# A change to a kernel

A Trainium2 kernel in Tile for eight cores. Each change is traced through the code before it is run; then its result is given, and at the end why.

## The inputs

From the reference program:

~~~python
kernel_name = 'mk_adaln_d1_jaxref_r8_32950c'
~~~

The reference program's inputs, by name, type and shape, before any split over the cores:

~~~text
L0_attn_x: bfloat16 [8, 512, 128]
L0_attn_w_q: bfloat16 [8, 8, 16]
L0_attn_w_k: bfloat16 [8, 8, 16]
L0_attn_w_v: bfloat16 [8, 8, 16]
L0_ffn_gate_w: bfloat16 [128, 32]
L0_ffn_shared_gate_w: bfloat16 [128, 256]
L0_ffn_shared_up_w: bfloat16 [128, 256]
L0_ffn_shared_down_w: bfloat16 [256, 128]
L0_ffn_routed_gate_w: bfloat16 [32, 128, 256]
L0_ffn_routed_up_w: bfloat16 [32, 128, 256]
L0_ffn_routed_down_w: bfloat16 [32, 256, 128]
L0_c: bfloat16 [8, 128]
L0_wmod: bfloat16 [128, 768]
~~~

## The kernel

This version passes the check below. Parts that the changes do not touch are left out, as marked.

~~~python
import contextlib
import itertools
import ml_dtypes
import numpy as np
from concourse import bass, mybir
from concourse.kernels.custom_comms.operand import DstId, remote_transfer
from concourse.libnrt import (
    TRN2_NUM_CORES_PER_NODE,
    PhysicalAddress,
    get_dma_mask_from_physical,
    logical_to_physical_core_id,
)
F32 = mybir.dt.float32
BF16 = mybir.dt.bfloat16
F16 = mybir.dt.float16
ALU = mybir.AluOpType
ACT = mybir.ActivationFunctionType
AX = mybir.AxisListType
GROUPS = [list(range(8))]
T, D, E, FF, NT = 512, 128, 32, 256, 4
C = 32
CAP = C
NX = 2
XB = 1024
CS = C + 1
OFF = 2048
NG = E * C // 128
NODE = TRN2_NUM_CORES_PER_NODE
ALL = ("core_a", "core_b", "hbm")
def input_shard_spec():
    return {"L0_attn_x": (ALL, None, None), "L0_c": (ALL, None)}
PIECES = [(0, range(1, 2)), (0, range(2, 4)), (1, range(1, 2)), (0, range(4, 8)), (1, range(2, 4)), (1, range(4, 8))]
def _phys(arm, rank):
    first = arm.logical - arm.logical % 8
    return logical_to_physical_core_id(first % NODE + rank, arm.node_id_4 & 1, trn_type="TRN2")
def _rank0(arm):
    return arm.pa.phys - arm.pa.phys % 8 + _phys(arm, 0) % 8
def _arrivals(arm, ranks):
    chip = arm.pa.phys - arm.pa.phys % 8
    return sum(get_dma_mask_from_physical(chip + _phys(arm, r) % 8, _rank0(arm)).bit_count() for r in ranks)
def _pack(parts):
    cols, spans, at = [], {}, 0
    for name, a in parts:
        raw = np.ascontiguousarray(a).view(np.uint16).reshape(128, -1)
        spans[name] = (at, at + raw.shape[1])
        at += raw.shape[1]
        cols.append(raw)
    return np.concatenate(cols, axis=1).view(ml_dtypes.bfloat16), spans
# ... lines 49 to 73 left out
    slots = (es[:, None] * CS + np.arange(C)[None, :]).reshape(-1) - OFF
# ... lines 75 to 100 left out
def kernel(tc, ins, outs):
    nc = tc.nc
    V, A, P, S, G = nc.vector, nc.scalar, nc.tensor, nc.sync, nc.gpsimd
# ... lines 104 to 114 left out
    ):
        turn_of = itertools.count()
        def big(shape, dt, name, k=None):
            return PS.tile(shape, dt, name=name, tag=f"big{next(turn_of) % 3 if k is None else k}", bufs=1)
        sm = lambda shape, dt, name: PS.tile(shape, dt, name=name, tag="sm", bufs=2)
        A.preload_act_table_set("natural_log_exp_and_others")
        onesb = K.tile([128, 128], BF16, name="onesb")
        G.memset(onesb[:], 1.0)
        eps = K.tile([128, 1], F32, name="eps")
        G.memset(eps[:], 1e-5)
        past = K.tile([128, 1], F32, name="past")
        G.memset(past[:], 0.0)
        every = [K.tile([128, len(PIECES[n][1]), NT * D // 2], BF16, name=f"every{n}") for n in range(len(PIECES))]
        for e in every:
            G.memset(e[:], 0.0)
        vhs = [K.tile([128, 2, 129], F16, name=f"vh{h}") for h in range(2)]
        for h in range(2):
            G.memset(vhs[h][:, :, 128:129], 1.0)
        x_sb = K.tile([128, NT, D], BF16, name="x_sb")
        S.dma_start(out=x_sb[:], in_=x[0].rearrange("(i p) d -> p i d", p=128))
        c_col = K.tile([128, 1], BF16, name="c_col")
        with nc.allow_non_contiguous_dma("column"):
            S.dma_start(out=c_col[:], in_=c[:, :].rearrange("o d -> d o"))
        wsm = K.tile([8, 3, 128], BF16, name="wsm")
        for n, nm in enumerate("qkv"):
            S.dma_start(out=wsm[:, n, :], in_=ins["L0_attn_w_" + nm][:, :, :].rearrange("q d h -> q (d h)"))
        wmod = K.tile([128, 6 * D], BF16, name="wmod")
        S.dma_start(out=wmod[:], in_=ins["L0_wmod"][:, :])
        cat = K.tile([128, ca_np.shape[1]], BF16, name="cat")
        S.dma_start(out=cat[:], in_=ca_d[:, :])
        rope = K.tile([128, 2, 2, 256], F32, name="rope")
        for h in range(2):
            S.dma_start(out=rope[:, h, :, :], in_=rope_d[h])
        cbt = K.tile([128, cb_np.shape[1]], BF16, name="cbt")
        S.dma_start(out=cbt[:], in_=cb_d[:, :])
        gatew = K.tile([128, E], BF16, name="gatew")
        S.dma_start(out=gatew[:], in_=ins["L0_ffn_gate_w"][:, :])
        cxt = K.tile([128, cx_np.shape[1]], BF16, name="cxt")
        S.dma_start(out=cxt[:], in_=cx_d[:, :])
        sgu = K.tile([128, 2, FF], BF16, name="sgu")
        S.dma_start(out=sgu[:, 0, :], in_=ins["L0_ffn_shared_gate_w"][:, :])
        S.dma_start(out=sgu[:, 1, :], in_=ins["L0_ffn_shared_up_w"][:, :])
        sdn = K.tile([128, 2, D], BF16, name="sdn")
        S.dma_start(out=sdn[:], in_=ins["L0_ffn_shared_down_w"][:, :].rearrange("(j p) d -> p j d", p=128))
        wgu, wdn = [], []
        for g in range(NG):
            gu = K.tile([128, 4, 2, FF], BF16, name=f"wgu{g}")
            dn = K.tile([128, 4, 2, D], BF16, name=f"wdn{g}")
            es = slice(4 * g, 4 * g + 4)
            S.dma_start(out=gu[:, :, 0, :], in_=ins["L0_ffn_routed_gate_w"][es].rearrange("e h f -> h e f"))
            S.dma_start(out=gu[:, :, 1, :], in_=ins["L0_ffn_routed_up_w"][es].rearrange("e h f -> h e f"))
            S.dma_start(out=dn[:], in_=ins["L0_ffn_routed_down_w"][es].rearrange("e (j p) d -> p e j d", j=2))
            wgu.append(gu)
            wdn.append(dn)
        def view(t, spans, name, dt=BF16):
            lo, hi = spans[name]
            ap = t[:, lo:hi]
            return ap if dt == BF16 else ap.bitcast(dt)
        identf, identb, ident16 = view(cat, ca_s, "identf", F32), view(cat, ca_s, "identb"), view(cat, ca_s, "ident16", F16)
        blk, sel = view(cat, ca_s, "blk"), view(cat, ca_s, "sel")
        maskb, tri = view(cbt, cb_s, "mask"), view(cbt, cb_s, "tri")
        cen, e33, iotac = view(cbt, cb_s, "cen", F32), view(cbt, cb_s, "e33", F32), view(cbt, cb_s, "iotac", F32)
        iota_s, ones16 = view(cbt, cb_s, "iotas", F16), view(cbt, cb_s, "ones16", F16)
        ranks_r, ranks_c, before = view(cxt, cx_s, "ranks", F16), view(cxt, cx_s, "ranksc", F32), view(cxt, cx_s, "before", F32)
        ecol, units = view(cxt, cx_s, "ecol", F32), view(cxt, cx_s, "units", F32)
        ALL4 = {mybir.EngineType.PE, mybir.EngineType.DVE, mybir.EngineType.Activation, mybir.EngineType.Pool}
        def moments(src, i, mv):
            st = W.tile([128, 6], F32, name="st")
            V.bn_stats(st[:], src)
            V.bn_aggr(mv[:, i, :], st[:])
        def rstd(out_, var, n):
            lv = W.tile([128, n], F32, name="lv", tag="lv", padded_shape=[128, 2])
            A.activation(lv[:], var, ACT.Ln, bias=eps[:])
            A.activation(out_, lv[:], ACT.Exp, scale=-0.5)
        mv1 = K.tile([128, NT, 2], F32, name="mv1")
        rs1 = K.tile([128, NT], F32, name="rs1")
        ec = K.tile([128, 1], F32, name="ec")
        sg1 = K.tile([128, 1], F32, name="sg1")
        schl = K.tile([128, 2], BF16, name="schl")
        mcol = K.tile([128, 6], F32, name="mcol")
        wb = K.tile([128, 5, 128], BF16, name="wb")
        gcol = K.tile([128, 2], F32, name="gcol")
        rope_t, qT, kT, vhi, vlo = {}, {}, {}, [], []
        t1s = {}
        def affine_in(tp):
            hT = W.tile([128, 256], F32, name="hT")
            A.activation(hT[:], tp[:], ACT.Identity, bias=mcol[:, 0:1], scale=mcol[:, 1:2])
            hh = W.tile([128, 256], BF16, name="hh")
            V.tensor_copy(hh[:], hT[:])
            hl = W.tile([128, 256], BF16, name="hl")
            return hh, hl, hT
        def affine_low(hh, hl, hT):
            V.tensor_tensor(hl[:], hT[:], hh[:], ALU.subtract)
        def project(n, h, hh, hl, _):
            pj = big([128, 2, 256], F32, "pj")
            for s in range(2):
                P.matmul(pj[:, s, :], wb[:, 2 * n + s, :], hh[:], start=True, stop=False)
                P.matmul(pj[:, s, :], wb[:, 2 * n + s, :], hl[:], start=False, stop=True)
            rope_t[n, h] = pj
        def rotate_mul(n, h):
            t1s[n, h] = W.tile([128, 2, 256], F32, name="t1")
            V.tensor_tensor(t1s[n, h][:], rope_t[n, h][:], rope[:, h, :, :], ALU.mult)
        def rotate_add(n, h):
            qt = K.tile([128, 256], F32, name=f"qk{n}{h}")
            (V if n else G).tensor_tensor(qt[:], t1s[n, h][:, 0, :], t1s[n, h][:, 1, :], ALU.add)
            (qT, kT)[n][h] = qt
        def rotate(n, h):
            rotate_mul(n, h)
            rotate_add(n, h)
        def values(hh, hl, _):
            vp = sm([128, 2, 128], F32, "vp")
            for k in range(2):
                ts = slice(128 * k, 128 * k + 128)
                P.matmul(vp[:, k, :], hh[:, ts], wb[:, 4, :], start=True, stop=False)
                P.matmul(vp[:, k, :], hl[:, ts], wb[:, 4, :], start=False, stop=True)
            return vp
        def values_out(h, vp):
            v32 = W.tile([128, 2, 128], F32, name="v32")
            V.tensor_tensor(v32[:], vp[:], ga_r[:].unsqueeze(1).broadcast_to([128, 2, 128]), ALU.mult)
            vh = vhs[h]
            A.copy(vh[:, :, 0:128], v32[:])
            vl = K.tile([128, 2, 128], F16, name=f"vl{h}")
            G.tensor_tensor(vl[:], v32[:], vh[:, :, 0:128], ALU.subtract)
            for k in range(2):
                vhi.append(vh[:, k, :])
                vlo.append(vl[:, k, :])
        def column_pair(col, name):
            c2 = K.tile([128, 2], BF16, name=name + "_c")
            G.tensor_copy(c2[:, 0:1], col)
            G.tensor_tensor(c2[:, 1:2], col, c2[:, 0:1], ALU.subtract)
            cf = K.tile([128, 2], F32, name=name + "_f")
            G.tensor_copy(cf[:], c2[:])
            return cf
        def row_of(cf, name):
            dg = K.tile([128, 2, 128], BF16, name=name + "_d")
            for h in range(2):
                A.mul(dg[:, h, :], identb, cf[:, h : h + 1])
            return dg
        def row_end(dg, name, r_ps):
            for h in range(2):
                P.matmul(r_ps, onesb[:], dg[:, h, :], start=(h == 0), stop=(h == 1))
            r = K.tile([128, 128], F32, name=name)
            A.copy(r[:], r_ps)
            return r
        misc = PS.tile([128, 512], F32, name="misc", tag="xs1", bufs=1)
        idle = PS.tile([128, 512], F32, name="idle", tag="xs0", bufs=1)
        def warm(n, cols=512):
            for _ in range(n):
                P.matmul(idle[:, 0:cols], onesb[:], onesb[:].unsqueeze(1).broadcast_to([128, cols // 128, 128]), start=True, stop=True)
        order = contextlib.ExitStack()
        order.enter_context(tc.manual_schedule(engines=ALL4))
        warm(10)
        A.activation(ec[:], c_col[:], ACT.Exp, scale=-1.0)
        st = [W.tile([128, 6], F32, name="st") for _ in range(NT)]
# ... lines 269 to 272 left out
        aggr(0)
        V.tensor_scalar(ec[:], ec[:], 1.0, None, ALU.add)
        stats(2)
        aggr(1)
        rstd(rs1[:, 0:2], mv1[:, 0:2, 1], 2)
        V.reciprocal(sg1[:], ec[:])
        stats(3)
        aggr(2)
# ... lines 281 to 283 left out
        V.scalar_tensor_tensor(schl[:, 1:2], sg1[:], c_col[:], schl[:, 0:1], ALU.mult, ALU.subtract)
        tp0 = sm([128, 256], F32, "tp")
        tp1 = sm([128, 256], F32, "tp")
        xn = K.tile([128, NT, D], F32, name="xn")
        def xnorm(i, tp):
            V.tensor_scalar(xn[:, i, :], x_sb[:, i, :], mv1[:, i, 0:1], rs1[:, i : i + 1], ALU.subtract, ALU.mult)
            P.transpose(tp[:, 128 * (i % 2) : 128 * (i % 2) + 128], xn[:, i, :], identf)
        wx_ps = big([128, 3, 128], F32, "wx_ps")
        P.matmul(wx_ps[:], sel[0:8, :], wsm[:], start=True, stop=True)
        mcol_ps = big([128, 6], F32, "mcol_ps")
        for i in range(6):
            plus1 = i % 3 == 1
            for h in range(2):
                P.matmul(mcol_ps[:, i : i + 1], wmod[:, 128 * i : 128 * i + 128], schl[:, h : h + 1], start=(h == 0), stop=(h == 1 and not plus1))
            if plus1:
                P.matmul(mcol_ps[:, i : i + 1], identb, onesb[:, 0:1], start=False, stop=True)
        xnorm(0, tp0)
        xnorm(1, tp0)
# ... lines 302 to 306 left out
        for s in range(2):
            G.tensor_copy(dst[:, :, :, s : s + 1], src[:, :, :, 1 - s : 2 - s])
        warm(3)
        xnorm(2, tp1)
        xnorm(3, tp1)
        m = mcol[:, 2:6:3]
        sgn = K.tile([128, 2], F32, name="sgn")
        ab = K.tile([128, 2], F32, name="ab")
        ga_c = K.tile([128, 2], BF16, name="ga_c")
        ga_f = K.tile([128, 2], F32, name="ga_f")
# ... lines 317 to 319 left out
        affine_low(*hid0)
        V.tensor_scalar(ab[:], ab[:], 0.25, None, ALU.max)
        V.tensor_tensor(wb[:, 4, :], wx_ps[:, 2, :], blk, ALU.mult)
        warm(1)
        project(0, 0, *hid0)
        hid1 = affine_in(tp1)
        V.scalar_tensor_tensor(gcol[:], sgn[:], -1.0, ab[:], ALU.add, ALU.mult)
        affine_low(*hid1)
        V.tensor_copy(ga_c[:, 0:1], gcol[:, 0:1])
        project(1, 0, *hid0)
        rotate(0, 0)
        V.tensor_tensor(ga_c[:, 1:2], gcol[:, 0:1], ga_c[:, 0:1], ALU.subtract)
        rotate_mul(1, 0)
        V.tensor_copy(ga_f[:], ga_c[:])
        rotate_add(1, 0)
        ga_d = row_of(ga_f, "ga_r")
        project(0, 1, *hid1)
        project(1, 1, *hid1)
        vp0 = values(*hid0)
        ga_r = row_end(ga_d, "ga_r", misc[:, 320:448])
        gw32 = K.tile([128, E], F32, name="gw32")
        g1 = K.tile([128, E], F32, name="g1")
        sb32 = K.tile([128, 128], F32, name="sb32")
        g20 = K.tile([128, 2, E], F32, name="g20")
        scb = K.tile([128, 2, 128], BF16, name="scb")
        mrow = K.tile([128, 2, 128], F32, name="mrow")
        sb_r, cb_r = mrow[:, 0, :], mrow[:, 1, :]
        def router():
            g2_ps = misc[:, 0:64].rearrange("p (n e) -> p n e", n=2)
            P.matmul(g2_ps[:, 0, :], cen, g1[:], start=True, stop=True)
            P.matmul(g2_ps[:, 1, :], sb32[:], gw32[:], start=True, stop=True)
            A.copy(g20[:], g2_ps)
        def ln2_rows():
            mrow_ps = misc[:, 64:320]
            for h in range(2):
                P.matmul(mrow_ps, scb[:, h, :], wmod[:, 384:640], start=(h == 0), stop=False)
            P.matmul(mrow_ps[:, 128:256], identb, onesb[:], start=False, stop=True)
            A.copy(mrow[:], mrow_ps.rearrange("p (a d) -> p a d", a=2))
        mv2 = K.tile([128, NT, 2], F32, name="mv2")
        rs2 = K.tile([128, NT], F32, name="rs2")
        x1b = K.tile([128, T], BF16, name="x1b")
        h2 = K.tile([128, NT, D], BF16, name="h2")
        hTb = K.tile([128, T], BF16, name="hTb")
        slot = K.tile([128, NT], F32, name="slot")
        score = K.tile([128, NT], F32, name="score")
        oh = K.tile([128, NT, E], BF16, name="oh")
        dgs = K.tile([128, NT, 128], F16, name="dgs")
        xs_ps = [PS.tile([128, 512], F32, name=f"xs_ps{h}", tag=f"xs{h}", bufs=1) for h in range(2)]
        before_silu = []
        sts = {}
        sps, nms, rls, lgss, lmaxs, ess, wss, nmrs = ({} for _ in range(8))
        pes, pTs, yts, zts, x1s, x1Ts, hts, pgs = ({} for _ in range(8))
        def scores(i):
            n = i + 1
            q = qT[i // 2][:, 128 * (i % 2) : 128 * (i % 2) + 128]
            sp = big([128, n * 128], F32, "sp")
            for j in range(0, n, 2):
                w = min(2, n - j) * 128
                last = j + 2 >= n
                P.matmul(sp[:, 128 * j : 128 * j + w], q, kT[j // 2][:, 0:w], start=True, stop=not last)
            P.matmul(sp[:, 128 * i : 128 * n], identb, maskb, start=False, stop=True)
            sps[i] = sp
        def row_max(i):
            nms[i] = W.tile([128, 1], F32, name="nm")
            V.reduce_max(nms[i][:], sps[i][:], axis=AX.X, negate=True)
        def expo(i):
            pe = W.tile([128, (i + 1) * 128], F16, name="pe", tag="pe", padded_shape=[128, 512])
            before_silu.append(A.activation(pe[:], sps[i][:], ACT.Exp, bias=nms[i][:]))
            pes[i] = pe
        def turn_p(i):
            n = i + 1
            if i < 3:
                pt_ps = PS.tile([128, n * 128], F16, name="pt_ps", tag="acc", bufs=1)
            else:
                pt_ps = big([128, n * 128], F16, "pt_ps", 1)
            for j in range(n):
                P.transpose(pt_ps[:, 128 * j : 128 * j + 128], pes[i][:, 128 * j : 128 * j + 128], ident16)
            sps[i] = pt_ps
        def turned_p(i):
            pTs[i] = W.tile([128, (i + 1) * 128], F16, name="pT", tag="pT", padded_shape=[128, 512])
            A.copy(pTs[i][:], sps[i][:])
        def attend(i):
            n, pr, k = i + 1, i // 2, i % 2
            if pr not in yts:
                yts[pr] = sm([128, 2, 129], F32, "yt")
            yt = yts[pr]
            for j in range(n):
                pj = pTs[i][:, 128 * j : 128 * j + 128]
                P.matmul(yt[:, k, :], pj, vhi[j], start=(j == 0), stop=False)
                P.matmul(yt[:, k, 0:128], pj, vlo[j], start=False, stop=(j == n - 1))
        def residual(pr):
            yt = yts[pr]
            zt = zts[pr] = big([128, 512], F32, "zt", 2) if pr else sm([128, 512], F32, "zt")
            rl = W.tile([128, 2], F32, name="rl")
            V.reciprocal(rl[:], yt[:, :, 128])
            x1 = x1s[pr] = W.tile([128, 2, D], F32, name="x1")
            for k in range(2):
                V.scalar_tensor_tensor(x1[:, k, :], yt[:, k, 0:128], rl[:, k : k + 1], x_sb[:, 2 * pr + k, :], ALU.mult, ALU.add)
                P.transpose(zt[:, 128 * k : 128 * k + 128], x1[:, k, :], identf)
        def stats2(pr, k):
            st = sts[pr, k] = W.tile([128, 6], F32, name="st")
            V.bn_stats(st[:], x1s[pr][:, k, :])
        def aggr2(pr, k):
            V.bn_aggr(mv2[:, 2 * pr + k, :], sts[pr, k][:])
        def rstd2(pr):
            rstd(rs2[:, 2 * pr : 2 * pr + 2], mv2[:, 2 * pr : 2 * pr + 2, 1], 2)
        def x1_turned(pr):
            x1Ts[pr] = W.tile([128, 256], F32, name="x1T")
            A.copy(x1Ts[pr][:], zts[pr][:, 0:256])
        def norm_bias(pr):
            ps = slice(2 * pr, 2 * pr + 2)
            nmrs[pr] = W.tile([128, 2], F32, name="nmr")
            V.scalar_tensor_tensor(nmrs[pr][:], mv2[:, ps, 0], -1.0, rs2[:, ps], ALU.mult, ALU.mult)
        def normed(i):
            pr, k = i // 2, i % 2
            ht = W.tile([128, D], BF16, name="ht")
            A.activation(ht[:], x1s[pr][:, k, :], ACT.Identity, bias=nmrs[pr][:, k : k + 1], scale=rs2[:, i : i + 1])
            hm = W.tile([128, D], F32, name="hm")
            G.tensor_tensor(hm[:], ht[:], cb_r, ALU.mult)
            G.tensor_tensor(h2[:, i, :], hm[:], sb_r, ALU.add)
        def logits_mm(pr):
            for k in range(2):
                P.matmul(zts[pr][:, 256 + 32 * k : 288 + 32 * k], x1Ts[pr][:, 128 * k : 128 * k + 128], g20[:, 0, :], start=True, stop=True)
        def logits(pr):
            lgs = lgss[pr] = W.tile([128, 2, E], F32, name="lgs")
            for k in range(2):
                lg = zts[pr][:, 256 + 32 * k : 288 + 32 * k]
                V.scalar_tensor_tensor(lgs[:, k, :], lg, rs2[:, 2 * pr + k : 2 * pr + k + 1], g20[:, 1, :], ALU.mult, ALU.add)
        def logit_max(pr):
            lmaxs[pr] = W.tile([128, 2], F32, name="lmax")
            V.tensor_reduce(lmaxs[pr][:], lgss[pr][:], AX.X, ALU.max)
        def chosen(pr):
            V.tensor_tensor(oh[:, 2 * pr : 2 * pr + 2, :], lgss[pr][:], lmaxs[pr][:].unsqueeze(2).broadcast_to([128, 2, E]), ALU.is_equal)
        def score_exp(pr):
            ess[pr] = W.tile([128, 2], F32, name="es_")
            before_silu.append(A.activation(ess[pr][:], lmaxs[pr][:], ACT.Exp, scale=-1.0))
        def score_add(pr):
            V.tensor_scalar(ess[pr][:], ess[pr][:], 1.0, None, ALU.add)
        def score_end(pr):
            V.reciprocal(score[:, 2 * pr : 2 * pr + 2], ess[pr][:])
        def ranks(pr):
            cum, ps = zts[pr][:, 320:384], slice(2 * pr, 2 * pr + 2)
            P.matmul(cum, tri, oh[:, ps, :].rearrange("p i e -> p (i e)"), start=True, stop=False)
            P.matmul(cum[:, E : 2 * E], onesb[:], oh[:, 2 * pr, :], start=False, stop=(pr == 0))
            for j in range(2 * pr):
                P.matmul(cum, onesb[:], oh[:, j : j + 1, :].broadcast_to([128, 2, E]), start=False, stop=(j == 2 * pr - 1))
        def slot_base(pr):
            ws = wss[pr] = W.tile([128, 2, E], F32, name="ws")
            e33b = e33.unsqueeze(1).broadcast_to([128, 2, E])
            V.scalar_tensor_tensor(ws[:], oh[:, 2 * pr : 2 * pr + 2, :], -float(OFF), e33b, ALU.mult, ALU.add)
        def slot_sum(pr):
            us = wss[pr, 1] = W.tile([128, 2, E], F32, name="us")
            cum = zts[pr][:, 320:384].rearrange("p (i e) -> p i e", i=2)
            V.scalar_tensor_tensor(us[:], cum, float(C), wss[pr][:], ALU.min, ALU.add)
        def slots(pr):
            V.tensor_reduce(slot[:, 2 * pr : 2 * pr + 2], wss[pr, 1][:], AX.X, ALU.min)
        def build(i, hs):
            pg = W.tile([128, 512 * len(hs)], BF16, name="pg", tag=f"pg{len(hs)}", bufs=3)
            lo = 512 * hs[0]
            V.tensor_scalar(pg[:], iota_s[:, lo : lo + 512 * len(hs)], slot[:, i : i + 1], score[:, i : i + 1], ALU.is_equal, ALU.mult)
            for h in hs:
                pgs[i, h] = pg[:, 512 * h - lo : 512 * h - lo + 512]
        def turn_h(pr):
            ht_ps = zts[pr][:, 384:512].bitcast(BF16)
            for k in range(2):
                P.transpose(ht_ps[:, 128 * k : 128 * k + 128], h2[:, 2 * pr + k, :], identb)
        def h_turned(pr):
            A.copy(hTb[:, 256 * pr : 256 * pr + 256], zts[pr][:, 384:512].bitcast(BF16))
        def x1_low(pr):
            G.tensor_copy(x1b[:, 256 * pr : 256 * pr + 256], x1Ts[pr][:])
        def gather(i, h):
            P.matmul(xs_ps[h][:], h2[:, i, :], pgs[i, h], start=(i == 0), stop=(i == NT - 1))
        def slot_diag(i):
            G.tensor_scalar(dgs[:, i, :], ident16, slot[:, i : i + 1], None, ALU.mult)
        gps, ups, acts = {}, {}, {}
        def shared_up(j, h):
            cs = slice(256 * h, 256 * h + 256)
            if j not in gps:
                gps[j] = big([128, T], F32, "gp", 2 * j)
                ups[j] = big([128, T], F32, "up", 1) if j == 0 else sm([128, T], F32, "up1")
            P.matmul(gps[j][:, cs], sgu[:, 0, 128 * j : 128 * j + 128], hTb[:, cs], start=True, stop=True)
            P.matmul(ups[j][:, cs], sgu[:, 1, 128 * j : 128 * j + 128], hTb[:, cs], start=True, stop=True)
        def shared_silu(j):
            sg = W.tile([128, T], BF16, name="sgl")
            A.activation(sg[:], gps[j][:], ACT.Silu)
            gps[j] = sg
        def shared_mul(j):
            at = W.tile([128, T], BF16, name="at")
            V.tensor_tensor(at[:], ups[j][:], gps[j][:], ALU.mult)
            acts[j] = at
        def shared_down(j):
            for i in range(NT):
                P.matmul(acc[:, i, :], acts[j][:, i::4], sdn[:, j, :], start=False, stop=False, skip_group_check=True)
        xsT = K.tile([128, E * C], BF16, name="xsT")
        srow_sb = K.tile([128, T], F16, name="srow_sb")
        gus, sgs, avs, ogs, ptgs, dps = ({} for _ in range(6))
        def up_gate(g):
            bank = (3, 0, 1, 2)[g % 4]
            shape = [128, 2, 2, 128]
            gu = big(shape, F32, "gu", bank) if bank < 3 else PS.tile(shape, F32, name="gu", tag="xs0", bufs=1)
            for j in range(4):
                xe = xsT[:, 128 * g + 32 * j : 128 * g + 32 * j + 32]
                for n in range(2):
                    for f in range(2):
                        P.matmul(gu[:, n, f, 32 * j : 32 * j + 32], wgu[g][:, j, n, 128 * f : 128 * f + 128], xe, start=True, stop=True)
            gus[g] = gu
        def silu(g):
            sgs[g] = W.tile([128, 2, 128], BF16, name="sgr")
            A.activation(sgs[g][:], gus[g][:, 0, :, :], ACT.Silu)
        def gated(g):
            avs[g] = W.tile([128, 2, 128], BF16, name="av")
            V.tensor_tensor(avs[g][:], gus[g][:, 1, :, :], sgs[g][:], ALU.mult)
        def down(g):
            if g % 2 == 0:
                dps[g // 2] = PS.tile([128, 3, D], F32, name="dp", tag="xs1", bufs=1)
            dp = dps[g // 2]
            for j in range(4):
                for f in range(2):
                    P.matmul(dp[32 * j : 32 * j + 32, g % 2, :], avs[g][:, f, 32 * j : 32 * j + 32], wdn[g][:, j, f, :], start=(f == 0), stop=(f == 1))
        def down_out(g):
            og = W.tile([128, 2, D], BF16, name="og")
            A.copy(og[:], dps[g // 2][:, 0:2, :])
            for k in range(2):
                ogs[g + k] = og[:, k, :]
        def spread(g, eng=V):
            ptg = W.tile([128, T], BF16, name="ptg", bufs=NG)
            eng.tensor_scalar(ptg[:], srow_sb[:], iotac[:, g : g + 1], None, ALU.is_equal)
            ptgs[g] = ptg
        def scatter(g):
            for i in range(NT):
                P.matmul(acc[:, i, :], ptgs[g][:, i::4], ogs[g], start=False, stop=(g == NG - 1), skip_group_check=True)
        X = {}
        def second_count():
            cn = PS.tile([128, 512], F32, name="cn", tag="acc", bufs=1)
            X["cn"] = cn
            cum4 = cn[:, 0 : NT * E].rearrange("p (i e) -> p i e", i=NT)
            P.matmul(cum4, tri, oh[:], start=True, stop=False, skip_group_check=True)
            for j in range(NT - 1):
                P.matmul(
                    cum4[:, j + 1 :, :], onesb[:], oh[:, j : j + 1, :].broadcast_to([128, NT - 1 - j, E]), start=False, stop=False, skip_group_check=True
                )
            for i in range(NT):
                P.matmul(cn[0:E, 128:129], oh[:, i, :], onesb[:, 0:1], start=False, stop=(i == NT - 1), skip_group_check=True)
            A.copy(cnt[:], cn[0:E, 128:129])
            G.tensor_scalar(over[:], cnt[:], float(CAP), None, ALU.is_gt)
            left = X["left"] = K.tile([E, 1], F32, name="left")
            G.tensor_scalar(left[:], cnt[:], float(2 * CAP), float(NX), ALU.is_gt, ALU.mult)
            before_silu.append(A.copy(cumS[:], cn[:, 0 : NT * E]))
        def second_number():
            cn = X["cn"]
            P.matmul(cn[:, 160 : 160 + E], over[:].broadcast_to([E, 128]), before[0:E, :], start=False, stop=True, skip_group_check=True)
            P.matmul(cn[0:E, 192:193], before[0:E, :], over[:], start=False, stop=True, skip_group_check=True)
        def second_numbered():
            cn, left = X["cn"], X["left"]
            nb = K.tile([E, 1], F32, name="nb")
            A.copy(nb[:], cn[0:E, 192:193])
            nrow = K.tile([128, E], F32, name="nrow")
            A.mul(nrow[:], cn[:, 160 : 160 + E], float(XB))
            pick = X["pick"] = K.tile([E, NX], F32, name="pick")
            G.tensor_scalar(pick[:], units[0:E, :], nb[:], over[:], ALU.is_equal, ALU.mult)
            G.tensor_tensor(left[:], left[:], nb[:], ALU.add)
            G.tensor_scalar(left[:], left[:], float(NX), over[:], ALU.is_ge, ALU.mult)
            key = X["key"] = K.tile([128, NT, E], F32, name="key")
            G.tensor_tensor(key[:], cumS[:].rearrange("p (i e) -> p i e", i=NT), nrow[:].unsqueeze(1).broadcast_to([128, NT, E]), ALU.add)
            G.tensor_tensor(key[:], key[:], oh[:], ALU.mult)
        def second_ids():
            cn = X["cn"]
            P.matmul(cn[0:1, 200 : 200 + NX], ecol[0:E, :], X["pick"][:], start=False, stop=True, skip_group_check=True)
            P.matmul(cn[0:1, 200 + NX : 201 + NX], cnt[:], X["left"][:], start=False, stop=True, skip_group_check=True)
        def second_load():
            V.tensor_copy(ids[:], X["cn"][0:1, 200 : 201 + NX])
            ev = [S.value_load(ids[0:1, u : u + 1], min_val=0, max_val=E - 1) for u in range(NX)]
            for n, nm in enumerate(("gate", "up")):
                for u in range(NX):
                    src = ins[f"L0_ffn_routed_{nm}_w"][bass.ds(ev[u], 1), :, :]
                    S.dma_start(out=xgu[:, u : u + 1, n, :], in_=src.rearrange("e h f -> h e f"))
            for u in range(NX):
                src = ins["L0_ffn_routed_down_w"][bass.ds(ev[u], 1), :, :]
                S.dma_start(out=xdn[:, u : u + 1, :, :], in_=src.rearrange("e (j p) d -> p e j d", j=2))
        def second_codes():
            code = X["code"] = K.tile([128, NT], F32, name="code")
            V.tensor_reduce(code[:], X["key"][:], AX.X, ALU.add)
        def second_match():
            rr = ranks_r.unsqueeze(1).broadcast_to([128, NT, NX * C])
            V.tensor_tensor(eqx[:], rr, X["code"][:].unsqueeze(2).broadcast_to([128, NT, NX * C]), ALU.is_equal)
            pgx = X["pgx"] = K.tile([128, NT, NX * C], BF16, name="pgx")
            G.tensor_tensor(pgx[:], eqx[:], score[:].unsqueeze(2).broadcast_to([128, NT, NX * C]), ALU.mult)
        def second_gather():
            xe = sm([128, 512], F32, "xe")
            xp, ep = xe[:, 0 : NX * C], xe[0 : NX * C, 128 : 128 + T // 2].bitcast(BF16)
            for i in range(NT):
                P.matmul(xp, h2[:, i, :], X["pgx"][:, i, :], start=(i == 0), stop=(i == NT - 1))
            for i in range(NT):
                P.transpose(ep[:, 128 * i : 128 * i + 128], eqx[:, i, :], identb)
            xx = X["xx"] = K.tile([128, NX * C], BF16, name="xx")
            A.copy(xx[:], xp)
            X["pt"] = K.tile([NX * C, T], BF16, name="ptx")
            A.copy(X["pt"][:], ep)
        def second_up():
            gu = X["gu"] = big([128, 2, 2, NX * C], F32, "gu", 0)
            for u in range(NX):
                for n in range(2):
                    for f in range(2):
                        P.matmul(
                            gu[:, n, f, C * u : C * u + C], xgu[:, u, n, 128 * f : 128 * f + 128], X["xx"][:, C * u : C * u + C], start=True, stop=True
                        )
        def second_act():
            X["sg"] = W.tile([128, 2, NX * C], BF16, name="sgx")
            A.activation(X["sg"][:], X["gu"][:, 0, :, :], ACT.Silu)
        def second_gated():
            sg = X["sg"]
            av = X["av"] = K.tile([128, 2, NX * C], BF16, name="avx")
            V.tensor_tensor(av[:], X["gu"][:, 1, :, :], sg[:], ALU.mult)
        def second_down():
            dp = dps[NG // 2 - 1]
            for u in range(NX):
                for f in range(2):
                    P.matmul(dp[C * u : C * u + C, 2, :], X["av"][:, f, C * u : C * u + C], xdn[:, u, f, :], start=(f == 0), stop=(f == 1))
        def second_out():
            X["og"] = K.tile([NX * C, D], BF16, name="ogx")
            V.tensor_copy(X["og"][:], dps[NG // 2 - 1][0 : NX * C, 2, :])
        def second_scatter():
            for i in range(NT):
                P.matmul(acc[:, i, :], X["pt"][:, i::4], X["og"][:], start=False, stop=False, skip_group_check=True)
        cumS = K.tile([128, NT * E], F32, name="cumS")
        cnt = K.tile([E, 1], F32, name="cnt")
        over = K.tile([E, 1], F32, name="over")
        ids = K.tile([1, NX + 1], mybir.dt.int32, name="ids")
        eqx = K.tile([128, NT, NX * C], BF16, name="eqx")
        xgu = K.tile([128, NX, 2, FF], BF16, name="xgu")
        xdn = K.tile([128, NX, 2, D], BF16, name="xdn")
        G.tensor_copy(gw32[:], gatew[:])
        G.tensor_copy(sb32[:], mcol[:, 3:4].broadcast_to([128, 128]))
        G.tensor_copy(scb[:], schl[:].unsqueeze(2).broadcast_to([128, 2, 128]))
        ln2_rows()
        rotate(0, 1)
        V.tensor_scalar(g1[:], gatew[:], mcol[:, 4:5], None, ALU.mult)
        scores(0)
        row_max(0)
        expo(0)
        router()
        rotate(1, 1)
        scores(1)
        vp1 = values(*hid1)
        turn_p(0)
        row_max(1)
        expo(1)
        values_out(0, vp0)
        turned_p(0)
        scores(3)
        values_out(1, vp1)
        row_max(3)
# ... lines 672 to 686 left out
        x1_turned(0)
        x1_low(0)
        for k in range(2):
            stats2(0, k)
        for k in range(2):
            aggr2(0, k)
        rstd2(0)
        norm_bias(0)
        logits_mm(0)
        residual(1)
        logits(0)
        normed(0)
        normed(1)
        x1_turned(1)
        stats2(1, 0)
        logit_max(0)
        score_exp(0)
        stats2(1, 1)
        chosen(0)
        aggr2(1, 0)
        aggr2(1, 1)
        rstd2(1)
        logits_mm(1)
        ranks(0)
        slot_base(0)
        slot_sum(0)
        slots(0)
        score_add(0)
        norm_bias(1)
        score_end(0)
        logits(1)
        normed(2)
        normed(3)
        logit_max(1)
        score_exp(1)
        build(0, (0, 1))
        chosen(1)
        ranks(1)
        for h in range(2):
            gather(0, h)
        slot_base(1)
        score_add(1)
        build(1, (0, 1))
        slot_sum(1)
        score_end(1)
        slots(1)
        turn_h(0)
        h_turned(0)
        for h in range(2):
            gather(1, h)
        x1_low(1)
        second_count()
        turn_h(1)
        h_turned(1)
        slot_diag(0)
        slot_diag(1)
        dcol = K.tile([128, 1], BF16, name="dcol")
        with nc.allow_low_precision("1/gb; its own reciprocal replaces gb"):
            V.reciprocal(dcol[:], gcol[:, 1:2])
        gbd = K.tile([128, 1], F32, name="gbd")
        V.reciprocal(gbd[:], dcol[:])
        dcolf = K.tile([128, 1], F32, name="dcolf")
        G.tensor_copy(dcolf[:], dcol[:])
        dd = K.tile([128, 128], BF16, name="dd")
        G.tensor_scalar(dd[:], identb, dcolf[:], None, ALU.mult)
        gb_f = column_pair(gbd[:], "gbd_r")
        gb_d = row_of(gb_f, "gbd_r")
        silu_set = A.preload_act_table(ACT.Silu)
        for e in before_silu:
            tc.add_manual_dep(
                silu_set.ins, e.ins.name, mybir.DependencyInfo(mybir.DependencyClass.NoSync, mybir.DependencyReason.DATA), reason="table after exp"
            )
        for h in range(2):
            shared_up(0, h)
            shared_up(1, h)
        slot_diag(2)
        slot_diag(3)
        build(2, (0, 1))
        build(3, (0,))
        build(3, (1,))
        gather(2, 0)
        gather(2, 1)
        gather(3, 0)
        second_number()
        gather(3, 1)
        gbd_r = row_end(gb_d, "gbd_r", sm([128, 128], F32, "gbd_ps")[:])
        A.copy(xsT[:, 0:256], xs_ps[0][:, 0:256])
        V.tensor_copy(xsT[:, 256:512], xs_ps[0][:, 256:512])
        up_gate(0)
        shared_silu(0)
        second_numbered()
        V.tensor_copy(xsT[:, 768:1024], xs_ps[1][:, 256:512])
        A.copy(xsT[:, 512:768], xs_ps[1][:, 0:256])
        up_gate(1)
        shared_mul(0)
        srow = sm([128, NT, 128], F32, "srow")
        for i in range(NT):
            P.matmul(srow[:, i, :], ones16, dgs[:, i, :], start=True, stop=True)
        silu(0)
        silu(1)
        shared_silu(1)
        gated(0)
        second_ids()
        up_gate(2)
        second_load()
        second_codes()
        gated(1)
        silu(2)
        A.copy(srow_sb[:], srow[:].rearrange("p i t -> p (i t)"))
        second_match()
        up_gate(3)
        acc = PS.tile([128, NT, 128], F32, name="acc_ps", tag="acc", bufs=1)
        for i in range(NT):
            P.matmul(acc[:, i, :], x1b[:, i::4], dd[:], start=(i == 0), stop=False, skip_group_check=True)
        up_gate(4)
        down(0)
        down(1)
        silu(3)
        down_out(0)
        silu(4)
        spread(0)
        gated(2)
        gated(3)
        spread(1)
        spread(3, G)
        up_gate(5)
        shared_down(0)
        second_gather()
        silu(5)
        gated(4)
        shared_mul(1)
        gated(5)
        down(2)
        down(3)
        down_out(2)
        scatter(0)
        scatter(1)
        up_gate(6)
        up_gate(7)
        spread(5, G)
        spread(2)
        spread(4)
        silu(6)
        silu(7)
        shared_down(1)
        down(4)
        down(5)
        down_out(4)
        scatter(2)
        scatter(3)
        second_up()
        second_act()
        gated(6)
        gated(7)
        spread(6)
        second_gated()
        spread(7, G)
        scatter(4)
        scatter(5)
        down(6)
        down(7)
        second_down()
        down_out(6)
        second_out()
        scatter(6)
        second_scatter()
        scatter(7)
        order.close()
        unserved = nc.values_load(ids[0:1, NX : NX + 1], min_val=0, max_val=T)
        with tc.For_i(CAP, unserved, CAP):
            base = K.tile([128, NT, E], F32, name="base")
            V.scalar_tensor_tensor(base[:], oh[:], -float(OFF), e33.unsqueeze(1).broadcast_to([128, NT, E]), ALU.mult, ALU.add)
            base1 = K.tile([128, NT], F32, name="base1")
            V.tensor_reduce(base1[:], base[:], AX.X, ALU.min)
            V.tensor_tensor(base[:], cumS[:].rearrange("p (i e) -> p i e", i=NT), oh[:], ALU.mult)
            rank_ = K.tile([128, NT], F32, name="rank_")
            V.tensor_reduce(rank_[:], base[:], AX.X, ALU.add)
            served = K.tile([128, NT], F32, name="served")
            V.tensor_reduce(served[:], eqx[:], AX.X, ALU.max)
            V.scalar_tensor_tensor(rank_[:], served[:], float(OFF), rank_[:], ALU.mult, ALU.add)
            V.tensor_scalar(past[:], past[:], float(CAP), None, ALU.add)
            V.tensor_scalar(rank_[:], rank_[:], past[:], None, ALU.subtract)
            late = W.tile([128, NT], F32, name="late")
            V.tensor_scalar(late[:], rank_[:], 0.0, None, ALU.is_ge)
            t = W.tile([128, NT], F32, name="late_t")
            V.scalar_tensor_tensor(t[:], rank_[:], -float(C), late[:], ALU.add, ALU.mult)
            V.tensor_scalar(t[:], t[:], 0.0, float(C), ALU.min, ALU.add)
            V.tensor_tensor(slot[:], t[:], base1[:], ALU.add)
            for i in range(NT):
                xs = [PS.tile([128, 512], F32, name=f"xs_ps{h}", tag=f"xs{h}", bufs=1) for h in range(2)] if i == 0 else xs
                for h in range(2):
                    build(i, (h,))
                    P.matmul(xs[h][:], h2[:, i, :], pgs[i, h], start=(i == 0), stop=(i == NT - 1))
                slot_diag(i)
            for h in range(2):
                A.copy(xsT[:, 512 * h : 512 * h + 512], xs[h][:])
            srow2 = sm([128, NT, 128], F32, "srow")
            for i in range(NT):
                P.matmul(srow2[:, i, :], ones16, dgs[:, i, :], start=True, stop=True)
            A.copy(srow_sb[:], srow2[:].rearrange("p i t -> p (i t)"))
            for g in range(0, NG, 2):
                for k in (g, g + 1):
                    up_gate(k)
                    silu(k)
                    gated(k)
                    spread(k)
                    down(k)
                down_out(g)
                scatter(g)
                scatter(g + 1)
        HD = NT * D // 2
        mine = [K.tile([128, HD], BF16, name=f"mine{h}") for h in range(2)]
        for h in range(2):
            V.tensor_tensor(
                mine[h][:].rearrange("p (i d) -> p i d", i=2), acc[:, 2 * h : 2 * h + 2, :], gbd_r[:].unsqueeze(1).broadcast_to([128, 2, 128]), ALU.mult
            )
        with tc.collective(replica_groups=GROUPS, shared_outs=[e[:] for e in every], sems=len(PIECES)) as cc:
            for arm in tc.SwitchCoreId([mybir.EngineType.Pool], n=4 * NODE):
                rank = arm.logical % 8
                dst = _rank0(arm)
# ... lines 907 to 933 left out
~~~

## The check

Each version is built for the chip and then run in the instruction-level simulator with its race detector on. The run must end, and the outputs must be finite and agree with the reference within bounds. A version can fail by a data race, a semaphore race, a deadlock, NaN or inf, wrong values, a read of memory that it has not written, or a refusal by the build. The simulator fills memory that was never written with NaN and refuses most reads of bytes that still belong to an earlier tile. Tile gives a tile its slot at its first write; tiles of one tag take their slots in the order in which the code first writes them, while other ready work may be reordered; a deadlock over slots is found when the kernel is built.

## Change 1, to the kernel above

~~~diff
--- before.py
+++ after.py
@@ -336,7 +336,7 @@
         project(0, 1, *hid1)
         project(1, 1, *hid1)
         vp0 = values(*hid0)
-        ga_r = row_end(ga_d, "ga_r", misc[:, 320:448])
+        ga_r = row_end(ga_d, "ga_r", PS.tile([128, 128], F32, name="ga_ps", tag="acc", bufs=1)[:])
         gw32 = K.tile([128, E], F32, name="gw32")
         g1 = K.tile([128, E], F32, name="g1")
         sb32 = K.tile([128, 128], F32, name="sb32")
@@ -348,13 +348,13 @@
             g2_ps = misc[:, 0:64].rearrange("p (n e) -> p n e", n=2)
             P.matmul(g2_ps[:, 0, :], cen, g1[:], start=True, stop=True)
             P.matmul(g2_ps[:, 1, :], sb32[:], gw32[:], start=True, stop=True)
-            A.copy(g20[:], g2_ps)
-        def ln2_rows():
             mrow_ps = misc[:, 64:320]
             for h in range(2):
                 P.matmul(mrow_ps, scb[:, h, :], wmod[:, 384:640], start=(h == 0), stop=False)
             P.matmul(mrow_ps[:, 128:256], identb, onesb[:], start=False, stop=True)
-            A.copy(mrow[:], mrow_ps.rearrange("p (a d) -> p a d", a=2))
+        def router_out():
+            A.copy(g20[:], misc[:, 0:64].rearrange("p (n e) -> p n e", n=2))
+            A.copy(mrow[:], misc[:, 64:320].rearrange("p (a d) -> p a d", a=2))
         mv2 = K.tile([128, NT, 2], F32, name="mv2")
         rs2 = K.tile([128, NT], F32, name="rs2")
         x1b = K.tile([128, T], BF16, name="x1b")
@@ -489,8 +489,11 @@
             G.tensor_copy(x1b[:, 256 * pr : 256 * pr + 256], x1Ts[pr][:])
         def gather(i, h):
             P.matmul(xs_ps[h][:], h2[:, i, :], pgs[i, h], start=(i == 0), stop=(i == NT - 1))
-        def slot_diag(i):
-            G.tensor_scalar(dgs[:, i, :], ident16, slot[:, i : i + 1], None, ALU.mult)
+        def slot_diag(i, eng=G):
+            if eng is A:
+                A.mul(dgs[:, i, :], ident16, slot[:, i : i + 1])
+            else:
+                eng.tensor_scalar(dgs[:, i, :], ident16, slot[:, i : i + 1], None, ALU.mult)
         gps, ups, acts = {}, {}, {}
         def shared_up(j, h):
             cs = slice(256 * h, 256 * h + 256)
@@ -651,17 +654,17 @@
         G.tensor_copy(gw32[:], gatew[:])
         G.tensor_copy(sb32[:], mcol[:, 3:4].broadcast_to([128, 128]))
         G.tensor_copy(scb[:], schl[:].unsqueeze(2).broadcast_to([128, 2, 128]))
-        ln2_rows()
         rotate(0, 1)
         V.tensor_scalar(g1[:], gatew[:], mcol[:, 4:5], None, ALU.mult)
         scores(0)
         row_max(0)
         expo(0)
-        router()
         rotate(1, 1)
         scores(1)
         vp1 = values(*hid1)
         turn_p(0)
+        router()
+        router_out()
         row_max(1)
         expo(1)
         values_out(0, vp0)
@@ -692,12 +695,24 @@
             aggr2(0, k)
         rstd2(0)
         norm_bias(0)
+        dcol = K.tile([128, 1], BF16, name="dcol")
+        with nc.allow_low_precision("1/gb; its own reciprocal replaces gb"):
+            V.reciprocal(dcol[:], gcol[:, 1:2])
+        gbd = K.tile([128, 1], F32, name="gbd")
+        V.reciprocal(gbd[:], dcol[:])
         logits_mm(0)
+        warm(2)
         residual(1)
+        warm(2)
         logits(0)
         normed(0)
         normed(1)
         x1_turned(1)
+        dcolf = K.tile([128, 1], F32, name="dcolf")
+        G.tensor_copy(dcolf[:], dcol[:])
+        dd = K.tile([128, 128], BF16, name="dd")
+        G.tensor_scalar(dd[:], identb, dcolf[:], None, ALU.mult)
+        gb_f = column_pair(gbd[:], "gbd_r")
         stats2(1, 0)
         logit_max(0)
         score_exp(0)
@@ -708,6 +723,7 @@
         rstd2(1)
         logits_mm(1)
         ranks(0)
+        warm(4)
         slot_base(0)
         slot_sum(0)
         slots(0)
@@ -719,135 +735,126 @@
         normed(3)
         logit_max(1)
         score_exp(1)
+        silu_set = A.preload_act_table(ACT.Silu)
+        for e in before_silu:
+            tc.add_manual_dep(
+                silu_set.ins, e.ins.name, mybir.DependencyInfo(mybir.DependencyClass.NoSync, mybir.DependencyReason.DATA), reason="table after exp"
+            )
+        gb_d = row_of(gb_f, "gbd_r")
         build(0, (0, 1))
         chosen(1)
         ranks(1)
-        for h in range(2):
-            gather(0, h)
         slot_base(1)
         score_add(1)
         build(1, (0, 1))
+        for h in range(2):
+            gather(0, h)
         slot_sum(1)
         score_end(1)
         slots(1)
         turn_h(0)
         h_turned(0)
+        second_count()
         for h in range(2):
             gather(1, h)
-        x1_low(1)
-        second_count()
-        turn_h(1)
-        h_turned(1)
+        shared_up(0, 0)
+        shared_up(1, 0)
+        slot_diag(2, A)
+        slot_diag(3, A)
         slot_diag(0)
         slot_diag(1)
-        dcol = K.tile([128, 1], BF16, name="dcol")
-        with nc.allow_low_precision("1/gb; its own reciprocal replaces gb"):
-            V.reciprocal(dcol[:], gcol[:, 1:2])
-        gbd = K.tile([128, 1], F32, name="gbd")
-        V.reciprocal(gbd[:], dcol[:])
-        dcolf = K.tile([128, 1], F32, name="dcolf")
-        G.tensor_copy(dcolf[:], dcol[:])
-        dd = K.tile([128, 128], BF16, name="dd")
-        G.tensor_scalar(dd[:], identb, dcolf[:], None, ALU.mult)
-        gb_f = column_pair(gbd[:], "gbd_r")
-        gb_d = row_of(gb_f, "gbd_r")
-        silu_set = A.preload_act_table(ACT.Silu)
-        for e in before_silu:
-            tc.add_manual_dep(
-                silu_set.ins, e.ins.name, mybir.DependencyInfo(mybir.DependencyClass.NoSync, mybir.DependencyReason.DATA), reason="table after exp"
-            )
-        for h in range(2):
-            shared_up(0, h)
-            shared_up(1, h)
-        slot_diag(2)
-        slot_diag(3)
         build(2, (0, 1))
         build(3, (0,))
         build(3, (1,))
         gather(2, 0)
         gather(2, 1)
+        turn_h(1)
+        h_turned(1)
         gather(3, 0)
+        gather(3, 1)
         second_number()
-        gather(3, 1)
-        gbd_r = row_end(gb_d, "gbd_r", sm([128, 128], F32, "gbd_ps")[:])
         A.copy(xsT[:, 0:256], xs_ps[0][:, 0:256])
         V.tensor_copy(xsT[:, 256:512], xs_ps[0][:, 256:512])
+        shared_up(0, 1)
+        shared_up(1, 1)
         up_gate(0)
-        shared_silu(0)
+        A.copy(xsT[:, 512:768], xs_ps[1][:, 0:256])
+        V.tensor_copy(xsT[:, 768:1024], xs_ps[1][:, 256:512])
         second_numbered()
-        V.tensor_copy(xsT[:, 768:1024], xs_ps[1][:, 256:512])
-        A.copy(xsT[:, 512:768], xs_ps[1][:, 0:256])
         up_gate(1)
-        shared_mul(0)
         srow = sm([128, NT, 128], F32, "srow")
         for i in range(NT):
             P.matmul(srow[:, i, :], ones16, dgs[:, i, :], start=True, stop=True)
+        gbd_r = row_end(gb_d, "gbd_r", X["cn"][:, 256:384])
         silu(0)
+        shared_silu(0)
         silu(1)
-        shared_silu(1)
         gated(0)
+        up_gate(2)
         second_ids()
-        up_gate(2)
         second_load()
-        second_codes()
         gated(1)
+        A.copy(srow_sb[:], srow[:].rearrange("p i t -> p (i t)"))
         silu(2)
-        A.copy(srow_sb[:], srow[:].rearrange("p i t -> p (i t)"))
-        second_match()
+        shared_mul(0)
         up_gate(3)
+        down(0)
+        down(1)
+        gated(2)
+        silu(3)
+        x1_low(1)
+        spread(0)
+        down_out(0)
+        spread(1)
         acc = PS.tile([128, NT, 128], F32, name="acc_ps", tag="acc", bufs=1)
         for i in range(NT):
             P.matmul(acc[:, i, :], x1b[:, i::4], dd[:], start=(i == 0), stop=False, skip_group_check=True)
         up_gate(4)
-        down(0)
-        down(1)
-        silu(3)
-        down_out(0)
+        shared_down(0)
+        shared_silu(1)
+        gated(3)
+        second_codes()
+        second_match()
+        spread(3, G)
         silu(4)
-        spread(0)
-        gated(2)
-        gated(3)
-        spread(1)
-        spread(3, G)
         up_gate(5)
-        shared_down(0)
-        second_gather()
-        silu(5)
-        gated(4)
-        shared_mul(1)
-        gated(5)
+        scatter(0)
+        scatter(1)
         down(2)
         down(3)
         down_out(2)
-        scatter(0)
-        scatter(1)
+        gated(4)
+        silu(5)
+        shared_mul(1)
+        gated(5)
         up_gate(6)
+        second_gather()
+        silu(6)
+        spread(2)
         up_gate(7)
-        spread(5, G)
-        spread(2)
-        spread(4)
-        silu(6)
-        silu(7)
         shared_down(1)
+        scatter(2)
         down(4)
         down(5)
+        gated(6)
+        silu(7)
         down_out(4)
-        scatter(2)
+        spread(5, G)
         scatter(3)
+        gated(7)
         second_up()
         second_act()
-        gated(6)
-        gated(7)
+        spread(4)
         spread(6)
         second_gated()
-        spread(7, G)
-        scatter(4)
-        scatter(5)
+        spread(7)
         down(6)
         down(7)
+        down_out(6)
+        scatter(4)
         second_down()
-        down_out(6)
         second_out()
+        scatter(5)
         scatter(6)
         second_scatter()
         scatter(7)
~~~

### Trace

1. The diff, hunk by hunk.
   - `ga_r` accumulates in a new PSUM tile `ga_ps`, tag `acc`, instead of `misc[:, 320:448]`.
   - `router` now holds the `mrow_ps` matmuls as well. Both evacuations move to `router_out`.
   - `slot_diag` gains an engine argument with an ACT branch.
   - The call of `ln2_rows` goes. `router(); router_out()` come after `turn_p(0)`.
   - `dcol`, `gbd`, `dcolf`, `dd` and `gb_f` move up, and `warm(2)`, `warm(2)` and `warm(4)` are added on `idle` (tag `xs0`).
   - The last hunk moves the table preload, `gb_d`, the gathers, `second_count`, `shared_up`, `turn_h(1)`, `shared_silu`, `shared_mul`, `second_*`, `down` and `scatter`. `gbd_r` now accumulates in `X["cn"][:, 256:384]`. Tags touched are `big0` to `big2`, `sm`, `xs0`, `xs1` and `acc`.

2. `ga_ps` on tag `acc`, bufs=1. Is its slot free, and is it given up in time? The printed `acc` users in code order are `ga_ps`, `pt_ps` for i<3, `cn`, and `acc_ps`. The only reader of `ga_ps` is `A.copy(r[:], r_ps)` inside `row_end`, which comes before `turn_p(0)`. The tile takes 512 bytes of one 2 KiB bank. Its two matmuls run start then stop. This closes.

3. `router` in `misc`. Do the groups sharing the bank disturb each other? `g2_ps` is two complete single matmuls in columns 0:32 and 32:64. The `mrow_ps` group then opens on 64:320 with start at h=0; that clears bits, not the data of 0:64. The Trainium skill's PSUM page says that `first_mm` clears the bits of the whole bank and leaves data. The h=1 matmul and the `identb` matmul then add on columns whose bits are set. `router_out` reads afterwards. `g1`, `sb32`, `gw32` and `scb` are written earlier in the code. `cb_r` and `sb_r` are first used in `normed(0)`, much later. This closes.

4. `slot_diag(2, A)` calls `A.mul(dgs[:, i, :], ident16, slot[:, i : i + 1])`. The scale is a [128,1] fp32 operand in SBUF, the same form as `A.mul(dg[:, h, :], identb, cf[:, h : h + 1])`. ScalarE takes per-partition scales. `slot[:, 2:4]` is written by `slots(1)`, which precedes it. Legal and written.

5. The added `warm` calls write `idle`, tag `xs0`. The next tile there, `xs_ps[0]`, gets its first write in `gather(0, 0)`, later than `warm(4)`. `misc` (tag `xs1`) is last read in `router_out`, before `gather(0, 1)`. The moved `dcol` chain reads `gcol[:, 1:2]`, written before `project(1, 0, ...)`. These close.

6. `gbd_r` inside `cn`. Does its start at h=0 ruin other groups? At that point the count, `second_number` and the `cum4` sums have all been issued. The start clears bits over the bank but keeps data. The later `second_ids` uses start=False on columns 200:203, whose bits were clear already and stay clear, so it overwrites. `cn` is 512 wide, so 256:384 is inside. Values are right.

7. Tag `big2` around `shared_up(1, 0)`. Who holds the bank? `residual(1)` does `zt = zts[pr] = big([128, 512], F32, "zt", 2) if pr else ...`, so `zts[1]` holds `big2`, bufs=1. Its accessors are the `residual(1)` transposes, `x1_turned(1)`, `logits_mm(1)`, `logits(1)`, `ranks(1)`, `slot_sum(1)`, `turn_h(1)` and `h_turned(1)`. `shared_up` at j=1 does `gps[j] = big([128, T], F32, "gp", 2 * j)`, that is k=2, also `big2`. In the earlier order `turn_h(1); h_turned(1)` stood before `shared_up(1, 0)`. In the new order the PE sequence is `gather(1,0)`, `gather(1,1)`, `shared_up(0,0)`, `shared_up(1,0)`, `gather(2,0)`, `gather(2,1)`, `turn_h(1)`.

8. Does anything let `gps[1]` go first or elsewhere? The tag has one slot. A slot is released only after all accessors of the earlier tile. `zts[1]` still has two to come: the PE transposes in `turn_h(1)` and the ACT copy in `h_turned(1)`. The section is under `tc.manual_schedule(engines=ALL4)`, and ALL4 includes PE and Activation; the name and the hand-placed order indicate that these engines issue in code order, so PE cannot take `turn_h(1)` past a waiting `shared_up(1, 0)`. The first `gps[1]` matmul waits for the release of `zts[1]`; the release waits for `turn_h(1)`; `turn_h(1)` sits behind that matmul on PE. This is a cycle.

9. Tag `big0` shows the same shape. `gps[0]` is `big(..., 0)`. `up_gate(1)` takes bank `(3, 0, 1, 2)[1]` = 0. The reader of `gps[0]` is `shared_silu(0)`, formerly before `up_gate(1)` and now after `silu(0)`. On ACT, `silu(0)` is preceded by the `gbd_r` copy, which needs PE matmuls placed after `up_gate(1)`. PE waits for ACT and ACT for PE: a second cycle.

10. `big1`: `up_gate(2)` takes bank 1, held by `ups[0]` until `shared_mul(0)`. That is now placed after `up_gate(2)` and `second_ids`. On DVE, the `ids` copy in `second_load` precedes `shared_mul(0)` and needs `second_ids`, which PE issues after `up_gate(2)`: a third cycle. `big2` again: `up_gate(3)` takes bank 2, held by `gps[1]` until `shared_silu(1)`. On ACT `shared_silu(1)` stands behind `silu(3)`, which reads `gus[3]` from `up_gate(3)`: a fourth.

11. The other tags. `sm` has two slots: at `up1`, `yt1` (last read in `residual(1)`) and `zts[0]` (last read in `h_turned(0)`) are both behind. `srow` follows and `xe` comes after the `srow_sb` copy. `xs1`: each `down_out` precedes the next pair's first `down`; `dps[3]` is read in columns 0:2 by `down_out(6)` and then written in column 2 by `second_down`. `xs0`: `up_gate(4)` comes after `silu(0)` and `gated(0)`. `acc_ps` comes after the `ids` and `gbd_r` copies. `scatter` uses `ptgs` and `ogs` written earlier: `scatter(2)` follows `spread(2)` and `down_out(2)`, and `scatter(4)` follows `spread(4)` and `down_out(4)`. No fault here.

12. Weighing. Steps 2 to 6 and 11 close. Steps 7 to 10 leave four slot cycles, each made by moving a tile's last accessor behind the first write of its successor. The earliest is `gps[1]` against `zts[1]` on `big2`, certain with code order on PE. It would be found when the kernel is built, before any value is computed. The remaining doubt is how strictly `manual_schedule` holds that order. The forecast is a deadlock.

Verdict before the run: it deadlocks (chance of passing: 5 in 100).

### Result

The version deadlocked.

~~~text
concourse.bass_interp.DeadlockException: Deadlock detected!
Tile gp_629 (needed by I-631, InstMatmult from kernel.py::503) is waiting for a slot of tag 'big2' of pool 'ps' (bufs=1); all of that tag's slots are held by zt_502.
If the tiles on a line above must be live at the same time, raise bufs= for their tag or give some of them another tag.
Core 0, ins I-632, InstMatmult from kernel.py::504 deadlocked waiting for instruction I-631, InstMatmult from kernel.py::503 to start in instruction I-632
Core 0, ins I-643, InstMatmult from kernel.py::491 deadlocked waiting for instruction I-632, InstMatmult from kernel.py::504 to start in instruction I-643
Core 0, ins I-644, InstMatmult from kernel.py::491 deadlocked waiting for instruction I-643, InstMatmult from kernel.py::491 to start in instruction I-644
Core 0, ins I-645, InstMatmult from kernel.py::485 deadlocked waiting for instruction I-644, InstMatmult from kernel.py::491 to start in instruction I-645
Core 0, ins I-646, InstMatmult from kernel.py::485 deadlocked waiting for instruction I-645, InstMatmult from kernel.py::485 to start in instruction I-646
Core 0, ins I-647, InstTensorCopy from kernel.py::487 deadlocked waiting for instruction I-646, InstMatmult from kernel.py::485 to complete in instruction I-647
Core 0, ins I-647, InstTensorCopy from kernel.py::487 deadlocked waiting for instruction I-645, InstMatmult from kernel.py::485 to complete in instruction I-647
Core 0, ins I-648, InstMatmult from kernel.py::491 deadlocked waiting for instruction I-643, InstMatmult from kernel.py::491 to start in instruction I-648
Core 0, ins I-648, InstMatmult from kernel.py::491 deadlocked waiting for instruction I-646, InstMatmult from kernel.py::485 to start in instruction I-648
Core 0, ins I-649, InstMatmult from kernel.py::491 deadlocked waiting for instruction I-648, InstMatmult from concourse/kernel
~~~

## Trying a fix

Steps 7 and 8 found it: `gp_629` is `gps[1]`, first written by I-631 at line 503. It wants `big2`, held by `zt_502`, that is `zts[1]`, whose transposes I-645 and I-646 and copy I-647 queue behind it. Steps 9 and 10 name the same slip on three more handovers.

~~~diff
--- before.py
+++ after.py
@@ -759,5 +759,4 @@
             gather(1, h)
         shared_up(0, 0)
-        shared_up(1, 0)
         slot_diag(2, A)
         slot_diag(3, A)
@@ -777,4 +776,5 @@
         V.tensor_copy(xsT[:, 256:512], xs_ps[0][:, 256:512])
         shared_up(0, 1)
+        shared_up(1, 0)
         shared_up(1, 1)
         up_gate(0)
@@ -782,4 +782,5 @@
         V.tensor_copy(xsT[:, 768:1024], xs_ps[1][:, 256:512])
         second_numbered()
+        shared_silu(0)
         up_gate(1)
         srow = sm([128, NT, 128], F32, "srow")
@@ -788,7 +789,7 @@
         gbd_r = row_end(gb_d, "gbd_r", X["cn"][:, 256:384])
         silu(0)
-        shared_silu(0)
         silu(1)
         gated(0)
+        shared_mul(0)
         up_gate(2)
         second_ids()
@@ -797,5 +798,5 @@
         A.copy(srow_sb[:], srow[:].rearrange("p i t -> p (i t)"))
         silu(2)
-        shared_mul(0)
+        shared_silu(1)
         up_gate(3)
         down(0)
@@ -812,5 +813,4 @@
         up_gate(4)
         shared_down(0)
-        shared_silu(1)
         gated(3)
         second_codes()
~~~

Each `big` slot's last use now precedes its next tile: `h_turned(1)` before `gps[1]`, `shared_silu(0)` before `up_gate(1)`, `shared_mul(0)` before `up_gate(2)`, `shared_silu(1)` before `up_gate(3)`. None of these waits on later PE work. `up1` still precedes `srow` on `sm`. Two risks remain: `gbd_r` opens a checked group inside the bank of `cn`, and the buffer count of `W` is not printed. A pass is likelier than not. Chance of passing: 83 in 100.

The patched version passed the check.

The run confirms that the patched version builds and passes the check; it was not run on a chip. The patch cures the fault by moving four handovers into a workable order, but no run tested a hunk alone. It gives up the change's early `shared_up(1, 0)` and its later places for `shared_silu(0)`, `shared_mul(0)` and `shared_silu(1)`. Moving `turn_h(1)` and `h_turned(1)` ahead of `shared_up(1, 0)` would also mend the first handover.

## Why change 1 failed

The rule that decides is the one that the message shows: a new tile needs a slot of its tag, a held slot comes free only after its tile's last accessor, and under `manual_schedule` PE cannot pass a waiting instruction to reach that accessor. Before the change, `turn_h(1)` and `h_turned(1)` were issued before either `shared_up` call for j=1, which protected these lines.

On a chip. The build stops while the instructions are being ordered, so no program exists and nothing reaches a chip.

The trace in hindsight. The forecast was right. Steps 7 and 8 decided it, and they hold.

The result settles the doubt about `manual_schedule`: the message shows each PE instruction waiting for the one before it.

The message does not reach the cycles of steps 9 and 10, and they were not run apart from the first one, but the code bears them out. The patched version has none of them: `shared_silu(0)` stands before `up_gate(1)`, `shared_mul(0)` before `up_gate(2)`, and `shared_silu(1)` before `up_gate(3)`.

In step 11, the `sm` holders before `up1` rest partly on left-out lines.

To carry over. When work is reordered on manually scheduled engines, check for each tag whose slots are all held that the accessors which must finish before a slot comes free, here `turn_h(1)` and `h_turned(1)`, do not wait, through an engine's order or through data, for the next tile's first write. Issuing them before that write ensures this; issuing one after it is a deadlock only where such a wait closes the cycle.
